# A change to a kernel

A Trainium2 kernel in Tile. Each change is traced through the code before it is run; then its result is given, and at the end why.

## The inputs

From the reference program:

~~~python
kernel_name = 'mk_prb_d1_jaxref_r4_309c20'
def setup_inputs(seed: int=0):
    np.random.seed(seed)
    _w = jnp.asarray
    def _L0_attn_setup():
        import jax, jax.numpy as jnp
        import numpy as np
        B, T, C = (8, 256, 512)
        def wkv(time_decay, time_first, k, v):
            w = -jnp.exp(time_decay)
            u = time_first
            b, t, c = k.shape
            k_t = jnp.transpose(k, (1, 0, 2))
            v_t = jnp.transpose(v, (1, 0, 2))
            def step(carry, kv):
                p, q, o = carry
                kt, vt = kv
                no = jnp.maximum(o, u + kt)
                A = jnp.exp(o - no)
                Bc = jnp.exp(u + kt - no)
                y = (A * p + Bc * vt) / (A * q + Bc)
                no2 = jnp.maximum(w + o, kt)
                A2 = jnp.exp(w + o - no2)
                B2 = jnp.exp(kt - no2)
                return ((A2 * p + B2 * vt, A2 * q + B2, no2), y)
            init = (jnp.zeros((b, c), k.dtype), jnp.zeros((b, c), k.dtype), jnp.full((b, c), -1e+38, k.dtype))
            _, y = jax.lax.scan(step, init, (k_t, v_t))
            return jnp.transpose(y, (1, 0, 2))
        key = jax.random.key(seed)
        k1, k2, k3, k4, k5 = jax.random.split(key, 5)
        x = jax.random.normal(k1, (B, T, C), dtype=jnp.float32)
        W_rvk = jax.random.normal(k2, (3 * C, C), dtype=jnp.float32) / np.sqrt(C).astype(np.float32)
        W_out = jax.random.normal(k3, (C, C), dtype=jnp.float32) / np.sqrt(C).astype(np.float32)
        time_decay = jax.random.normal(k4, (C,), dtype=jnp.float32) * 0.1
        time_first = jax.random.normal(k5, (C,), dtype=jnp.float32) * 0.1
        return {'x': x, 'W_rvk': W_rvk, 'W_out': W_out, 'time_decay': time_decay, 'time_first': time_first}
    _L0_attn_in = _L0_attn_setup()
    def _L0_ffn_setup():
        import jax, jax.numpy as jnp
        import numpy as np
        B, S, H = (2, 512, 512)
        INTER = 256
        N_ROUTED = 8
        ZERO = 4
        TOTAL = N_ROUTED + ZERO
        TOP_K = 2
        SCALE = 1.5
        key = jax.random.key(seed)
        k0, k1, k2, k3, k4, k5 = jax.random.split(key, 6)
        w = 0.02
        return {'hidden_states': jax.random.normal(k0, (B, S, H), jnp.float32), 'classifier_w': jax.random.normal(k1, (TOTAL, H), jnp.float32) * w, 'e_score_correction_bias': jax.random.normal(k2, (TOTAL,), jnp.float32) * w, 'gate_w': jax.random.normal(k3, (N_ROUTED, INTER, H), jnp.float32) * w, 'up_w': jax.random.normal(k4, (N_ROUTED, INTER, H), jnp.float32) * w, 'down_w': jax.random.normal(k5, (N_ROUTED, H, INTER), jnp.float32) * w}
    _L0_ffn_in = _L0_ffn_setup()
    _d = {'L0_attn_x': _L0_attn_in['x'], 'L0_attn_W_rvk': _L0_attn_in['W_rvk'], 'L0_attn_W_out': _L0_attn_in['W_out'], 'L0_attn_time_decay': _L0_attn_in['time_decay'], 'L0_attn_time_first': _L0_attn_in['time_first'], 'L0_ffn_classifier_w': _L0_ffn_in['classifier_w'], 'L0_ffn_e_score_correction_bias': _L0_ffn_in['e_score_correction_bias'], 'L0_ffn_gate_w': _L0_ffn_in['gate_w'], 'L0_ffn_up_w': _L0_ffn_in['up_w'], 'L0_ffn_down_w': _L0_ffn_in['down_w']}
    _x0 = _d['L0_attn_x']
    _d['L0_attn_x'] = jax.random.normal(jax.random.fold_in(jax.random.key(seed), 1), (1, 2048, 512), dtype=_x0.dtype)
    del _x0
    return _d
~~~

## The kernel

This version passes the check below. Parts that the changes do not touch are left out, as marked.

~~~python
from contextlib import ExitStack
import numpy as np
import concourse.bass as bass
import concourse.tile as tile
from concourse import mybir
from concourse._compat import with_exitstack
from concourse.masks import make_identity, make_upper_triangular
F32 = mybir.dt.float32
BF16 = mybir.dt.bfloat16
I32 = mybir.dt.int32
U16 = mybir.dt.uint16
AF = mybir.ActivationFunctionType
ALU = mybir.AluOpType
AX = mybir.AxisListType
SP = mybir.EngineType.SP
P = 128
T = 2048
C = 512
CC = C // P
TB = 512
NTB = T // TB
NJ = TB // P
NT = T // P
E = 8
ET = 12
INTER = 256
IC = INTER // P
SCALE = 1.5
EPS = 1e-5
LOW = -3.0e38
O_INIT = -1.0e38
MIXED = 2
GROUP = 32
TILES = 23
MIXED_AT = (3, 7)
MAX_TILES = 40
FAR = 8192.0
NV = 5
QW = 32
@with_exitstack
def layer(ctx: ExitStack, tc: tile.TileContext, x, w_rvk, w_out, decay, first, cls, ebias, gu, down, out):
    nc = tc.nc
    def pool(name, bufs, **kw):
        return ctx.enter_context(tc.tile_pool(name=name, bufs=bufs, **kw))
    const = pool("const", 1)
    keep = pool("keep", 1)
    xyp = pool("xy", 5)
    ewp = pool("ew", 3)
    gathered = pool("gathered", 2)
    wk1 = pool("wk1", 1)
    rows = pool("rows", 3)
    basep = pool("base", 4)
    rp = pool("route", 1)
    small = pool("small", 2)
    kvp = pool("kv", 5)
    erp = pool("er", 4)
    wk = pool("wk", 2)
    ex_p = pool("exp", 2)
    dram = pool("dram", 1, space=bass.MemoryType.DRAM)
    ps_mm = pool("ps_mm", 2, space=bass.MemoryType.PSUM)
    ps_gu = pool("ps_gu", 2, space=bass.MemoryType.PSUM)
    ps_o = pool("ps_o", 2, space=bass.MemoryType.PSUM)
    ps_tr = pool("ps_tr", 2, space=bass.MemoryType.PSUM)
    xs = dram.tile([T, C], F32, tag="xs", name="xs")
    xt = {}
    def load_x(b):
        if b < 3:
            t = ewp.tile([P, NJ, C], F32, tag="gw", name=f"x{b}")
        else:
            t = xyp.tile([P, NJ, C], F32, tag="xy", name=f"x{b}")
        for j in range(NJ):
            i = b * NJ + j
            nc.sync.dma_start(t[:, j, :], x[i * P : (i + 1) * P, :])
            xt[i] = t[:, j, :]
    wrvk_sb = {}
    def load_w(n):
        wrvk_sb[n] = keep.tile([P, CC, C], F32, tag=f"wrvk{n}", name=f"wrvk{n}")
        nc.sync.dma_start(wrvk_sb[n], w_rvk[n])
    load_x(0)
    load_w(2)
    cls_sb = const.tile([P, CC, QW], F32, tag="cls", name="cls_sb")
# ... lines 82 to 87 left out
    bias_sb = const.tile([P, ET], F32, tag="bias", name="bias_sb")
    nc.sync.dma_start(bias_sb, ebias.partition_broadcast(P))
    wdec = const.tile([P, CC], F32, tag="wdec", name="wdec")
    nc.sync.dma_start(wdec, decay)
    first_sb = const.tile([P, CC], F32, tag="first", name="first_sb")
    nc.sync.dma_start(first_sb, first)
    wout_sb = keep.tile([P, CC, C], F32, tag="wout", name="wout_sb")
    nc.sync.dma_start(wout_sb, w_out)
    def store_xn(b):
        for j in range(NJ):
            i = b * NJ + j
            nc.sync.dma_start(xs[i * P : (i + 1) * P, :], xt[i])
    ones = const.tile([P, P], BF16, tag="ones", name="ones")
    nc.vector.memset(ones, 1.0)
    blank = basep.tile([P, C], F32, tag="base", name="blank")
    nc.gpsimd.memset(blank, 0.0)
    def begin_output():
        nc.gpsimd.tensor_copy(spare[:, 1:2], mx[:, 0:1])
        for b in range(NTB):
            bs = slice(b * TB, (b + 1) * TB)
            nc.gpsimd.dma_start(out[bs, :], x[bs, :])
        nc.gpsimd.dma_start(out[T:, :], blank)
    ident = const.tile([P, P], F32, tag="ident", name="ident")
    make_identity(nc, ident)
    eps_sb = const.tile([P, 2], F32, tag="eps", name="eps_sb")
    nc.gpsimd.memset(eps_sb[:, 0:1], EPS)
    quarters = const.tile([P, ET], F32, tag="quarters", name="quarters")
    nc.gpsimd.tensor_add(quarters, ident[:, 0:ET], ident[:, QW : QW + ET])
    for q in range(2, CC):
        nc.gpsimd.tensor_add(quarters, quarters, ident[:, q * QW : q * QW + ET])
    before = const.tile([P, P], BF16, tag="before", name="before")
    make_upper_triangular(nc, before, 1.0, diag=False)
    rank = const.tile([P, ET], F32, tag="rank", name="rank")
    for n in range(ET):
        nc.gpsimd.memset(rank[:, n : n + 1], float(ET - n))
    def iota(shape, pattern, cm, tag, dt, base=0):
        i32 = rp.tile([P, *shape], I32, tag=f"{tag}_i", name=f"{tag}_i")
        nc.gpsimd.iota(i32, pattern=pattern, base=base, channel_multiplier=cm)
        t = const.tile([P, *shape], dt, tag=tag, name=tag)
        nc.gpsimd.tensor_copy(t, i32)
        return t
    lane = iota([P], [[1, P]], 0, "lane", BF16)
    tiles128 = iota([MAX_TILES], [[P, MAX_TILES]], 0, "tiles128", BF16)
    tiles_f = iota([MAX_TILES], [[P, MAX_TILES]], 0, "tiles_f", F32)
    number = iota([MIXED], [[1, MIXED]], 0, "number", F32, 1)
    expert = iota([E], [[1, E]], 0, "expert", F32)
    tok_j = iota([2, NT], [[0, 2], [1, NT]], 0, "tok_j", BF16, 1)
    tok_p = iota([1], [[0, 1]], 1, "tok_p", F32)
    spare = iota([2], [[0, 2]], 1, "spare", F32, T + P)
    vals = rp.tile([P, 2, NT, NV], BF16, tag="vals", name="vals")
    nc.gpsimd.tensor_copy(vals[:, :, :, 0], tok_j)
    nc.gpsimd.tensor_copy(vals[:, :, :, 1], tok_p.unsqueeze(1).to_broadcast([P, 2, NT]))
    one8 = rp.tile([P, E], F32, tag="one8", name="one8")
    nc.gpsimd.memset(one8, 1.0)
    hotb = rp.tile([P, NT + 1, E], BF16, tag="hotb", name="hotb")
    nc.gpsimd.memset(hotb[:, NT, :], 0.0)
    state = []
    for c in range(CC):
        s = const.tile([P, 5], F32, tag=f"state{c}", name=f"state{c}")
        nc.gpsimd.memset(s, 0.0)
        nc.gpsimd.memset(s[:, 0:1], O_INIT)
        state.append(s)
    nc.scalar.activation(eps_sb[:, 1:2], eps_sb[:, 0:1], AF.Sqrt)
    mv = const.tile([P, NT, 2], F32, tag="mv", name="mv")
    rstd = const.tile([P, NT], F32, tag="rstd", name="rstd")
    shift = const.tile([P, NT], F32, tag="shift", name="shift")
    xnT = {}
    pl = ps_o.tile([P, NT, ET], F32, tag="o", name="pl")
    def norm(b):
        js = slice(b * NJ, (b + 1) * NJ)
        for j in range(NJ):
            i = b * NJ + j
            st = small.tile([P, 6], F32, tag="st", name=f"st{i}")
            nc.vector.bn_stats(st, xt[i])
            nc.vector.bn_aggr(mv[:, i, :], st)
        var = mv[:, js, 1]
        ve = small.tile([P, NJ], F32, tag="ve", name=f"ve{b}")
        nc.vector.tensor_scalar_add(ve, var, EPS)
        sd = small.tile([P, NJ], F32, tag="sd", name=f"sd{b}")
        nc.scalar.activation(sd, var, AF.Sqrt, bias=eps_sb[:, 0:1])
        r0 = small.tile([P, NJ], F32, tag="r0", name=f"r0{b}")
        nc.vector.reciprocal(r0, sd)
        sq = small.tile([P, NJ], F32, tag="sq", name=f"sq{b}")
        nc.vector.tensor_mul(sq, r0, r0)
        nc.vector.tensor_mul(sq, sq, ve)
        nc.vector.tensor_scalar(sq, sq, -0.5, 1.5, ALU.mult, ALU.add)
        nc.vector.tensor_mul(rstd[:, js], r0, sq)
        nc.vector.scalar_tensor_tensor(shift[:, js], mv[:, js, 0], -1.0, rstd[:, js], ALU.mult, ALU.mult)
        for j in range(NJ):
            i = b * NJ + j
            t, r = xt[i], rstd[:, i : i + 1]
            if j % 2 == 0:
                nc.vector.tensor_scalar(t, t, mv[:, i, 0:1], r, ALU.subtract, ALU.mult)
            else:
                nc.scalar.activation(t, t, AF.Identity, bias=shift[:, i : i + 1], scale=r)
        store_xn(b)
    def turn_block(b):
        xnT[b] = xyp.tile([P, CC, TB], F32, tag="xy", name=f"xnT{b}")
        for c in range(CC):
            if c % 2 == 0:
                pt = ps_tr.tile([P, TB], F32, tag="tr", name=f"pt{b}_{c}")
            else:
                pt = ps_gu.tile([P, TB], F32, tag="gu", name=f"pt{b}_{c}")
            for j in range(NJ):
                nc.tensor.transpose(pt[:, j * P : (j + 1) * P], xt[b * NJ + j][:, c * P : (c + 1) * P], ident)
            nc.scalar.copy(xnT[b][:, c, :], pt)
    lgs = {}
    def logits(b):
        lg = ps_tr.tile([P, TB], F32, tag="tr", name=f"lg{b}")
        for c in range(CC):
            nc.tensor.matmul(
                lg[c * QW : (c + 1) * QW, :],
                cls_sb[:, c, :],
                xnT[b][:, c, :],
                start=True,
                stop=True,
                tile_position=(0, c * QW),
            )
        lgs[b] = rows.tile([P, TB], F32, tag="rb", name=f"lgs{b}")
        nc.scalar.copy(lgs[b], lg)
    def add_quarters(b):
        for j in range(NJ):
            nc.tensor.matmul(
                pl[:, b * NJ + j, :], lgs[b][:, j * P : (j + 1) * P], quarters, start=True, stop=True
            )
    yT, kvr = {}, {}
    def project(b, c, parts=(("k", 2), ("v", 1), ("r", 0))):
        n = f"{b}_{c}"
        for name, m in parts:
            ps = ps_mm.tile([P, TB], F32, tag="mm", name=f"p{name}{n}")
            for k in range(CC):
                nc.tensor.matmul(
                    ps,
                    wrvk_sb[m][:, k, c * P : (c + 1) * P],
                    xnT[b][:, k, :],
                    start=(k == 0),
                    stop=(k == CC - 1),
                )
                if k < CC - 1:
                    yield
            t = (erp if name == "r" else kvp).tile([P, TB], F32, tag=name, name=f"{name}{n}")
            if name == "r":
                nc.scalar.activation(t, ps, AF.Exp, scale=-1.0)
            else:
                nc.scalar.copy(t, ps)
            kvr[b, c, name] = t
            yield
    def scan(b, c):
        n = f"{b}_{c}"
        s = state[c]
        w, cf = wdec[:, c : c + 1], cfac[:, c : c + 1]
        k = kvr[b, c, "k"]
        if c == 0:
            yT[b] = xyp.tile([P, CC, TB], F32, tag="xy", name=f"yT{b}")
        obv = wk.tile([P, 3, TB + 1], F32, tag="obv", name=f"obv{n}")
        nc.vector.tensor_copy(obv[:, :, 0:1], s[:, 0:3].unsqueeze(2))
        o, bs, bvs = (obv[:, m, 0:TB] for m in range(3))
        o2, b2, bv = (obv[:, m, 1 : TB + 1] for m in range(3))
        nc.vector.tensor_tensor_scan(o2, w.to_broadcast([P, TB]), k, s[:, 0:1], ALU.add, ALU.max)
        a2 = wk.tile([P, TB], F32, tag="a2", name=f"a2{n}")
        nc.vector.scalar_tensor_tensor(a2, o, w, o2, ALU.add, ALU.subtract)
        nc.vector.tensor_sub(b2, k, o2)
        yield
        nc.scalar.activation(a2, a2, AF.Exp)
        nc.scalar.activation(b2, b2, AF.Exp)
        yield
        v = kvr[b, c, "v"]
        sums = wk1.tile([P, 2, TB], F32, tag="sums", name=f"sums{n}")
        sq, sp = sums[:, 0, :], sums[:, 1, :]
        nc.vector.tensor_tensor_scan(sq, bs, a2, s[:, 3:4], ALU.add, ALU.mult)
        nc.vector.tensor_mul(bv, b2, v)
        nc.vector.tensor_tensor_scan(sp, bvs, a2, s[:, 4:5], ALU.add, ALU.mult)
        er = kvr[b, c, "r"]
        den = wk1.tile([P, TB], F32, tag="den", name=f"den{n}")
        nc.vector.scalar_tensor_tensor(den, b2, cf, sq, ALU.mult, ALU.add)
        nc.vector.scalar_tensor_tensor(den, er, 1.0, den, ALU.add, ALU.mult)
        num = wk.tile([P, TB], F32, tag="a2", name=f"num{n}")
        nc.vector.scalar_tensor_tensor(num, bv, cf, sp, ALU.mult, ALU.add)
        yield
        if b + 1 < NTB:
            nc.gpsimd.tensor_copy(s[:, 0:3].unsqueeze(2), obv[:, :, TB : TB + 1])
            nc.scalar.copy(s[:, 3:5].unsqueeze(2), sums[:, :, TB - 1 : TB])
        nc.vector.reciprocal(den, den)
        nc.vector.tensor_mul(yT[b][:, c, :], num, den)
        yield
    units = [(b, c) for b in range(NTB) for c in range(CC)]
    LEAD = 4
    def whole(gen):
        for _ in gen:
            pass
    def all_products():
        for name, m in (("k", 2), ("v", 1), ("r", 0)):
            for u in range(2):
                yield from project(*units[u], ((name, m),))
        for u in range(2, len(units)):
            yield from project(*units[u])
    products = all_products()
    def fill(n):
        for _ in range(n):
            next(products, None)
    manual = ExitStack()
    manual.enter_context(tc.manual_schedule())
    warm = ps_mm.tile([P, TB], F32, tag="mm", name="warm")
    for _ in range(26):
        nc.tensor.matmul(
            warm, ones, ones.unsqueeze(1).to_broadcast([P, TB // P, P]), start=True, stop=True
        )
    norm(0)
    turn_block(0)
    for b in range(NTB):
        if b + 1 < NTB:
            norm(b + 1)
        fill(1 if b else 2)
        logits(b)
        fill(1 if b else 3)
        if b + 1 < NTB:
            turn_block(b + 1)
        add_quarters(b)
    def wide(tag, n=1):
        shape = [P, NT, ET] if n == 1 else [P, n, NT, ET]
        return rp.tile(shape, F32, tag=tag, name=tag)
    def narrow(tag):
        return rp.tile([P, NT], F32, tag=tag, name=tag)
    def per_expert(a):
        return a.unsqueeze(2).to_broadcast([P, NT, ET])
    def per_tile(a, n=ET):
        return a.unsqueeze(1).to_broadcast([P, NT, n])
    mx = narrow("mx")
    nc.vector.tensor_reduce(mx, pl, AX.X, ALU.max)
    probs = wide("probs")
    nc.vector.tensor_tensor(probs, pl, per_expert(mx), ALU.subtract)
    nc.scalar.activation(probs, probs, AF.Exp)
    nc.scalar.activation(wdec, wdec, AF.Exp)
    begin_output()
    sm = narrow("sm")
# ... lines 323 to 328 left out
    def best(n):
        top = narrow("top")
        nc.vector.tensor_reduce(top, biased, AX.X, ALU.max)
        h = hot[:, n]
        nc.vector.tensor_tensor(h, biased, per_expert(top), ALU.is_equal)
        nc.vector.tensor_tensor(h, h, per_tile(rank), ALU.mult)
        at = narrow("at")
        nc.vector.tensor_reduce(at, h, AX.X, ALU.max)
        nc.vector.tensor_tensor(h, h, per_expert(at), ALU.is_equal)
# ... lines 338 to 340 left out
    nc.vector.tensor_add(hotb[:, :NT, :], hot[:, 0, :, :E], hot[:, 1, :, :E])
    fill(9)
    pc = ps_o.tile([P, NT + 1, E], F32, tag="o", name="pc")
    nc.tensor.matmul(
        pc, ones, hotb[:, NT, :].unsqueeze(1).to_broadcast([P, NT + 1, E]), start=True, stop=False
    )
    for j in range(NT):
        nc.tensor.matmul(
            pc[:, j + 1 :, :],
            ones,
            hotb[:, j, :].unsqueeze(1).to_broadcast([P, NT - j, E]),
            start=False,
            stop=False,
        )
    nc.tensor.matmul(pc, before, hotb, start=False, stop=True)
    hot8 = rp.tile([P, 2, NT, E], F32, tag="hot8", name="hot8")
    nc.vector.tensor_copy(hot8, hot[:, :, :, :E])
    real = rp.tile([P, 2, NT], F32, tag="real", name="real")
    nc.vector.tensor_reduce(real, hot8, AX.X, ALU.add)
    far = rp.tile([P, 2, NT], F32, tag="far", name="far")
    nc.vector.tensor_scalar(far, real, -FAR, FAR, ALU.mult, ALU.add)
    nc.vector.tensor_tensor(hot, hot, probs.unsqueeze(1).to_broadcast([P, 2, NT, ET]), ALU.mult)
    wts = rp.tile([P, 2, NT], F32, tag="wts", name="wts")
    nc.vector.tensor_reduce(wts, hot[:, :, :, :E], AX.X, ALU.add)
    nc.vector.tensor_scalar_mul(wts, wts, 0.5 * SCALE)
    for n in range(3):
        nc.vector.tensor_copy(vals[:, :, :, 2 + n], wts)
        if n < 2:
            nc.vector.tensor_sub(wts, wts, vals[:, :, :, 2 + n])
    def narrow8(tag, dt=F32):
        return rp.tile([P, E], dt, tag=tag, name=tag)
    up_i = narrow8("up_i", I32)
    nc.vector.tensor_scalar(up_i, pc[:, NT, :], GROUP - 1.0, 0.0, ALU.add, ALU.max)
    split_i = const.tile([P, 2, E], I32, tag="split_i", name="split_i")
    nc.vector.tensor_single_scalar(split_i[:, 0, :], up_i, 2 * T - P, ALU.bitwise_and)
    nc.vector.tensor_single_scalar(split_i[:, 1, :], up_i, P - GROUP, ALU.bitwise_and)
    split = rp.tile([P, 2, E], F32, tag="split", name="split")
# ... lines 378 to 381 left out
    turns = rp.tile([P, 2, E], F32, tag="turns", name="turns")
    taken = rp.tile([P, 2, E], F32, tag="taken", name="taken")
# ... lines 384 to 396 left out
    pos = rp.tile([P, NT, E], F32, tag="pos", name="pos")
    nc.vector.tensor_tensor(pos, pc[:, :NT, :], per_tile(base, E), ALU.add)
    there = rp.tile([P, 2, E], F32, tag="there", name="there")
# ... lines 400 to 410 left out
    moved = rp.tile([P, NT, E], F32, tag="moved", name="moved")
# ... lines 412 to 414 left out
    picked = rp.tile([P, 2, NT, E], F32, tag="picked", name="picked")
# ... lines 416 to 418 left out
    slot = rp.tile([P, 2, NT], F32, tag="slot", name="slot")
    nc.vector.tensor_reduce(slot, picked, AX.X, ALU.add)
    slot_i = const.tile([P, 2, NT], I32, tag="slot_i", name="slot_i")
    nc.vector.tensor_copy(slot_i, slot)
    low_i = rp.tile([P, 2, NT], I32, tag="low_i", name="low_i")
    nc.vector.tensor_single_scalar(low_i, slot_i, P - 1, ALU.bitwise_and)
    low = rp.tile([P, 2, NT], BF16, tag="low", name="low")
    nc.vector.tensor_copy(low, low_i)
    high_b = rp.tile([P, 2, NT], BF16, tag="high_b", name="high_b")
    nc.vector.tensor_sub(far, far, low)
    nc.vector.tensor_add(high_b, far, slot)
    def place_tiles():
        later = rp.tile([P, MAX_TILES, E - 1], F32, tag="later", name="later")
        nc.vector.tensor_tensor(
            later,
            tiles_f.unsqueeze(2).to_broadcast([P, MAX_TILES, E - 1]),
            ends[:, : E - 1].unsqueeze(1).to_broadcast([P, MAX_TILES, E - 1]),
            ALU.is_ge,
        )
        which = rp.tile([P, MAX_TILES + 1], F32, tag="which", name="which")
        nc.vector.tensor_reduce(which[:, :MAX_TILES], later, AX.X, ALU.add)
        nc.vector.tensor_scalar_mul(which[:, MAX_TILES:], ends[:, E - 1 :], 1.0 / P)
        which_i = const.tile([P, MAX_TILES + 1], I32, tag="which_i", name="which_i")
        nc.vector.tensor_copy(which_i, which)
        return which_i
    NK = 2 * NT
    lowhot = xyp.tile([P, NK, P], BF16, tag="xy", name="lowhot")
    pi = ps_o.tile([P, NV, MAX_TILES], F32, tag="o", name="pi")
    fill(18)
    for m in range(2):
        ks = slice(m * NT, (m + 1) * NT)
        nc.vector.tensor_tensor(
            lowhot[:, ks, :],
            lane.unsqueeze(1).to_broadcast([P, NT, P]),
            low[:, m].unsqueeze(2).to_broadcast([P, NT, P]),
            ALU.is_equal,
        )
        hh = rp.tile([P, NT, MAX_TILES], BF16, tag="hh", name=f"hh{m}")
        nc.vector.tensor_tensor(
            hh,
            tiles128.unsqueeze(1).to_broadcast([P, NT, MAX_TILES]),
            high_b[:, m].unsqueeze(2).to_broadcast([P, NT, MAX_TILES]),
            ALU.is_equal,
        )
        tok = ewp.tile([P, NT, NV, MAX_TILES], BF16, tag="gw", name=f"tok{m}")
        nc.vector.tensor_tensor(
            tok,
            hh.unsqueeze(2).to_broadcast([P, NT, NV, MAX_TILES]),
            vals[:, m].unsqueeze(3).to_broadcast([P, NT, NV, MAX_TILES]),
            ALU.mult,
        )
        for j in range(NT):
            k = m * NT + j
            nc.tensor.matmul(pi, lowhot[:, k, :], tok[:, j], start=(k == 0), stop=(k == NK - 1))
        if m == 0:
            which_i = place_tiles()
            fill(7)
    nc.vector.tensor_scalar_mul(wdec, wdec, -1.0)
    cfac = const.tile([P, CC], F32, tag="cfac", name="cfac")
    nc.vector.tensor_add(cfac, first_sb, wdec)
    nc.scalar.activation(cfac, cfac, AF.Exp)
    zero = rp.tile([P, 2, NT], F32, tag="zero", name="zero")
    nc.vector.tensor_reduce(zero, hot[:, :, :, E:], AX.X, ALU.add)
    zw = const.tile([P, NT], F32, tag="zw", name="zw")
    nc.vector.tensor_add(zw, zero[:, 0], zero[:, 1])
    nc.vector.tensor_scalar_mul(zw, zw, SCALE)
    pis = rp.tile([P, NV, MAX_TILES], F32, tag="pis", name="pis")
    nc.vector.tensor_copy(pis, pi)
    token = rp.tile([P, MAX_TILES], F32, tag="token", name="token")
    nc.vector.scalar_tensor_tensor(token, pis[:, 0], float(P), pis[:, 1], ALU.mult, ALU.add)
    token_i = const.tile([P, MAX_TILES], I32, tag="token_i", name="token_i")
    nc.vector.tensor_scalar(token_i, token, -float(P), 0.0, ALU.add, ALU.max)
    empty = rp.tile([P, MAX_TILES], F32, tag="empty", name="empty")
    nc.vector.tensor_scalar(empty, token, float(P), spare[:, 0:1], ALU.is_lt, ALU.mult)
    to_i = const.tile([P, MAX_TILES], I32, tag="to_i", name="to_i")
    nc.vector.scalar_tensor_tensor(to_i, token, -float(P), empty, ALU.add, ALU.add)
    wplace = const.tile([P, MAX_TILES], F32, tag="wplace", name="wplace")
    nc.vector.tensor_add(wplace, pis[:, 3], pis[:, 4])
    nc.vector.tensor_add(wplace, wplace, pis[:, 2])
    late = rp.tile([P, 1 + MIXED], F32, tag="late", name="late")
    nc.vector.tensor_single_scalar(late[:, 0:1], tok_p, float(P - GROUP), ALU.is_ge)
    nc.vector.tensor_add(late[:, 1:], token[:, :MIXED], empty[:, :MIXED])
    nc.vector.tensor_scalar(late[:, 1:], late[:, 1:], spare[:, 0:1], late[:, 0:1], ALU.subtract, ALU.mult)
    late_i = const.tile([P, MIXED], I32, tag="late_i", name="late_i")
    nc.vector.tensor_scalar(late_i, late[:, 1:], spare[:, 0:1], -float(P), ALU.add, ALU.add)
    turn8 = rp.tile([P, 2, E], F32, tag="turn8", name="turn8")
    nc.vector.tensor_mul(turn8, turns, taken)
    owns = rp.tile([P, MIXED, 2, E], F32, tag="owns", name="owns")
# ... lines 507 to 515 left out
    owner = rp.tile([P, MIXED, 2], F32, tag="owner", name="owner")
    nc.vector.tensor_reduce(owner, owns, AX.X, ALU.add)
    owner_i = const.tile([P, MIXED, 2], I32, tag="owner_i", name="owner_i")
# ... lines 519 to 521 left out
    for m, at in enumerate(MIXED_AT):
        seq.insert(at, m)
    def column(i):
        return seq[i] if i < TILES else 0
    def is_mixed(i):
        return i < TILES and seq[i] < MIXED
    parts = [(i, h) for i in range(TILES) for h in range(1 + is_mixed(i))]
    ahead = [sum(p[0] < i for p in parts) for i in range(TILES + 1)]
    def gather(i, token=token_i):
        xg = gathered.tile([P, C], F32, tag="xg", name=f"xg{i}")
        nc.gpsimd.indirect_dma_start(
            out=xg,
            out_offset=None,
            in_=xs,
            in_offset=bass.IndirectOffsetOnAxis(ap=token[:, column(i) : column(i) + 1], axis=0),
        )
        st.setdefault(i, {"w": [], "e": [], "d": []})["xg"] = xg
    def fetch(i, h=0, which=None):
# ... lines 540 to 549 left out
        w = ewp.tile([P, CC, 2 * INTER], F32, tag="gw", name=f"gw{i}_{h}")
# ... lines 551 to 554 left out
    def fetch_down(i, h=0):
        d = ewp.tile([P, IC, C], F32, tag="dw", name=f"dw{i}_{h}")
        nc.sync.dma_start(d, down[bass.ds(st[i]["e"][h], 1)].rearrange("o p c n -> p (o c) n"))
        st[i]["d"].append(d)
    fetched = {"w": 0, "d": 0}
    def fetch_parts(what, i):
        while fetched[what] < min(ahead[i] + 3, len(parts)):
            (fetch if what == "w" else fetch_down)(*parts[fetched[what]])
            fetched[what] += 1
    def product(i, out_, lhs, rhs, c, last):
        if not is_mixed(i):
            nc.tensor.matmul(out_, lhs[:, c, :], rhs[0][:, c, :], start=(c == 0), stop=(c == last))
# ... lines 567 to 577 left out
    def turn(i):
        pt = ps_tr.tile([P, CC, P], F32, tag="tr", name=f"px{i}")
        for c in range(CC):
            nc.tensor.transpose(pt[:, c, :], st[i]["xg"][:, c * P : (c + 1) * P], ident)
        xgT = wk1.tile([P, CC, P], F32, tag="xgT", name=f"xgT{i}")
        nc.scalar.copy(xgT, pt)
        st[i]["xgT"] = xgT
    def flip(i):
        xp = wk1.tile([P, 2, C], U16, tag="xp", name=f"xp{i}")
        nc.scalar.copy(xp, st[i]["xg"].bitcast(U16).rearrange("p (c h) -> p h c", h=2))
        xq = ex_p.tile([P, 2 * CC, P], U16, tag="xq", name=f"xq{i}")
        nc.sync.dma_start_transpose(xq, xp.rearrange("p h c -> p (h c)"))
        st[i]["xq"] = xq
    def unite(i):
        xgT = wk1.tile([P, CC, P], F32, tag="xgT", name=f"xgT{i}")
        nc.scalar.copy(
            xgT.bitcast(U16).rearrange("p c (t h) -> p c t h", h=2),
            st[i]["xq"].rearrange("p (h c) t -> p c t h", h=2),
        )
        st[i]["xgT"] = xgT
    def up(i, cs):
        if 0 in cs:
            st[i]["pg"] = ps_gu.tile([P, 2, INTER], F32, tag="gu", name=f"pg{i}")
        pg = st[i]["pg"]
        for c in cs:
            product(i, pg, st[i]["xgT"], st[i]["w"], c, CC - 1)
    def activate(i):
        pg = st[i]["pg"]
        th = wk1.tile([P, INTER], F32, tag="th", name=f"th{i}")
        nc.scalar.activation(th, pg[:, 0, :], AF.Tanh, scale=0.5)
        nc.vector.scalar_tensor_tensor(th, th, 1.0, pg[:, 0, :], ALU.add, ALU.mult)
        act = ex_p.tile([P, INTER], F32, tag="act", name=f"act{i}")
        nc.vector.tensor_mul(act, th, pg[:, 1, :])
        st[i]["act"] = act
    def turn_act(i):
        pt = ps_tr.tile([P, IC, P], F32, tag="tr", name=f"pa{i}")
        for c in range(IC):
            nc.tensor.transpose(pt[:, c, :], st[i]["act"][:, c * P : (c + 1) * P], ident)
        actT = wk1.tile([P, IC, P], F32, tag="ap", name=f"actT{i}")
        nc.scalar.copy(actT, pt)
        st[i]["actT"] = actT
    def flip_act(i):
        ap = wk1.tile([P, 2, INTER], U16, tag="ap", name=f"ap{i}")
        nc.scalar.copy(ap, st[i]["act"].bitcast(U16).rearrange("p (c h) -> p h c", h=2))
        aq = wk1.tile([P, 2 * IC, P], U16, tag="aq", name=f"aq{i}")
        nc.sync.dma_start_transpose(aq, ap.rearrange("p h c -> p (h c)"))
        st[i]["aq"] = aq
    def unite_act(i):
        actT = wk1.tile([P, IC, P], F32, tag="actT", name=f"actT{i}")
        nc.scalar.copy(
            actT.bitcast(U16).rearrange("p c (t h) -> p c t h", h=2),
            st[i]["aq"].rearrange("p (h c) t -> p c t h", h=2),
        )
        st[i]["actT"] = actT
    def finish(i, weight=wplace, to=to_i):
        po = ps_o.tile([P, C], F32, tag="o", name=f"po{i}")
        for c in range(IC):
            product(i, po, st[i]["actT"], st[i]["d"], c, IC - 1)
        yo = rows.tile([P, C], F32, tag="rb", name=f"yo{i}")
        nc.scalar.activation(yo, po, AF.Identity, scale=weight[:, column(i) : column(i) + 1])
        k = column(i)
        def scatter(ps, index):
            nc.gpsimd.indirect_dma_start(
                out=out,
                out_offset=bass.IndirectOffsetOnAxis(ap=index, axis=0),
                in_=yo[ps],
                in_offset=None,
                compute_op=ALU.add,
            )
# ... lines 647 to 652 left out
    held = []
    def scatter_held():
        while held:
            held.pop()()
# ... lines 657 to 670 left out
    def second_half(i, n):
        if i + 1 < n:
            unite(i + 1)
        if i + 2 < n:
            flip(i + 2)
        if i > 1:
            finish(i - 2)
        if i == n - 1:
            finish(i - 1)
        if i > 0:
            fetch_parts("d", i - 1)
    xrows, orows = {}, {}
    def read_xn(b, js=range(NJ)):
        if b >= NTB - 2:
            t = ewp.tile([P, NJ, C], F32, tag="gw", name=f"xrows{b}")
        for j in js:
            i = b * NJ + j
            if b >= NTB - 2:
                xrows[i] = t[:, j, :]
            else:
                xrows[i] = basep.tile([P, C], F32, tag="base", name=f"xrow{i}")
            nc.sync.dma_start(xrows[i], xs[i * P : (i + 1) * P, :])
    def read_out(b):
        t = xyp.tile([P, NJ, C], F32, tag="xy", name=f"orows{b}")
        for j in range(NJ):
            i = b * NJ + j
            orows[i] = t[:, j, :]
            nc.sync.dma_start(orows[i], out[i * P : (i + 1) * P, :])
            nc.vector.scalar_tensor_tensor(
                orows[i], xrows[i], zw[:, i : i + 1], orows[i], ALU.mult, ALU.add
            )
    def attention(b, js=range(NJ)):
        for j in js:
            i = b * NJ + j
            if i < (NTB - 2) * NJ - 2:
                po = ps_tr.tile([P, C], F32, tag="tr", name=f"pw{i}")
            elif j >= 2 if i in orows else j % 2 == 1:
                po = ps_mm.tile([P, C], F32, tag="mm", name=f"pw{i}")
            else:
                po = ps_o.tile([P, C], F32, tag="o", name=f"pw{i}")
            if i == NT - 1:
                for h, ph in enumerate((po, ps_tr.tile([P, C // 2], F32, tag="tr", name="pw_last"))):
                    hs = slice(h * C // 2, (h + 1) * C // 2)
                    for c in range(CC):
                        nc.tensor.matmul(
                            ph[:, : C // 2],
                            yT[b][:, c, j * P : (j + 1) * P],
                            wout_sb[:, c, hs],
                            start=(c == 0),
                            stop=(c == CC - 1),
                        )
                        yield
                    nc.vector.tensor_add(orows[i][:, hs], orows[i][:, hs], ph[:, : C // 2])
                    nc.sync.dma_start(out[i * P : (i + 1) * P, hs], orows[i][:, hs])
                continue
            for c in range(CC):
                nc.tensor.matmul(
                    po,
                    yT[b][:, c, j * P : (j + 1) * P],
                    wout_sb[:, c, :],
                    start=(c == 0),
                    stop=(c == CC - 1),
                )
                yield
            if i in orows:
                nc.vector.tensor_add(orows[i], orows[i], po)
                nc.sync.dma_start(out[i * P : (i + 1) * P, :], orows[i])
            else:
                nc.vector.scalar_tensor_tensor(
                    xrows[i], xrows[i], zw[:, i : i + 1], po, ALU.mult, ALU.add
                )
                nc.gpsimd.dma_start(out[i * P : (i + 1) * P, :], xrows[i], accum_op=ALU.add)
    gather(0)
    gather(1)
    for i in range(2):
        fetch(i)
        fetch_down(i)
        fetched["w"] += 1
        fetched["d"] += 1
    fill(2)
    stages = [scan(*u) for u in units]
    next(stages[0])
    fill(3)
    next(stages[0])
    fill(4)
    next(stages[0])
    flip(0)
    flip(1)
    fill(5)
    next(stages[0])
    gather(2)
    unite(0)
    UNIT = 19.0
    after = {12: (0, 0), 13: (0, 1), 18: (0, 2), 19: (0, 3), 32: (1, 0), 33: (1, 1), 40: (1, 2), 41: (1, 3)}
    groups = 3 * (len(units) - LEAD) - 2 + len(after)
    total = groups * 3.43 + TILES * 5.2
    table = []
    def plan(at, what, *args):
        table.append((at, iter([(what, *args)]) if args else what))
    for u in range(1, len(units)):
        for at in (0, 4, 6, 12):
            plan((u - 1) * UNIT - 7 + at, stages[u])
    one = total / groups / CC
    for m in range(groups):
        if m in after:
            b, j = after[m]
            group = attention(b, [j])
            plan(CC * m * one - 16, read_xn, b, [j])
            plan(CC * (m + 2 - j % 2) * one + 1, group)
        else:
            group = products
        for k in range(CC):
            plan((CC * m + k) * one, group)
    spread = (total - 12) / TILES
    for i in range(TILES):
        plan(4 + spread * i, first_half, i, TILES)
        plan(4 + spread * (i + 0.6), second_half, i, TILES)
    plan(6 + spread * (TILES - 1), read_xn, NTB - 2)
    plan(7 + spread * TILES, read_xn, NTB - 1)
    plan(4 + spread * TILES, turn_act, TILES - 1)
    plan(7 + spread * TILES, finish, TILES - 1)
    for _, work in sorted(table, key=lambda entry: entry[0]):
        todo = next(work, None)
        if todo:
            todo[0](*todo[1:])
    whole(attention(NTB - 2))
    manual.close()
    count = nc.values_load(
        which_i[0:1, MAX_TILES : MAX_TILES + 1],
        min_val=0,
        max_val=MAX_TILES,
        skip_runtime_bounds_check_because="a sum of E counts of at most 16, with 4096 places in all",
    )
    with tc.If(count > TILES):
        with tc.For_i(TILES, MAX_TILES, 1) as i:
# ... lines 806 to 808 left out
            ):
                cols[name] = small.tile([P, 1], dt, tag=f"col_{name}", name=f"col_{name}")
# ... lines 811 to 824 left out
):
    import concourse.bacc as bacc
    from concourse.bass_utils import run_bass_kernel_spmd
    def arr(a):
        return np.asarray(a)
    def rows(w):
        return arr(w).reshape(-1, CC, P).transpose(2, 1, 0)
# ... lines 832 to 846 left out
    for name, a in laid.items():
        a = np.ascontiguousarray(a)
        arrays[f"in_{name}_dram"] = a
        args.append(
            nc.dram_tensor(f"in_{name}_dram", a.shape, mybir.dt.from_np(a.dtype), kind="ExternalInput").ap()
        )
    args.append(nc.dram_tensor("out_0_dram", (T + P, C), F32, kind="ExternalOutput").ap())
# ... lines 854 to 858 left out
~~~

## The check

Each version is built for the chip and then run in the instruction-level simulator with its race detector on. The run must end, and the outputs must be finite and agree with the reference within bounds. A version can fail by a data race, a semaphore race, a deadlock, NaN or inf, wrong values, a read of memory that it has not written, or a refusal by the build. The simulator fills memory that was never written with NaN and refuses most reads of bytes that still belong to an earlier tile. Tile gives a tile its slot at its first write; tiles of one tag take their slots in the order in which the code first writes them, while other ready work may be reordered; a deadlock over slots is found when the kernel is built. The race detector takes semaphore waits and drains, with what follows from them, as order. Queue order serves between TensorE's matmuls and transposes, except in the row-tile case below; on another engine it does not order a compute instruction's write after an earlier compute instruction's read, whatever the distance. It also counts as data races, when nothing orders them, two engines on one PSUM bank and 32-partition quadrant, reads included; two matmuls from different row tiles of one tiling mode into one bank and quadrant; and two Pool instructions in which different Q7 cores both read or both write the same 16 partitions, the cores being counted from each operand's start partition. A wait on an engine's compute instruction covers its earlier compute instructions. Most reads of SBUF or PSUM bytes last written under another tensor's name are refused, padding included.

## Change 1, to the kernel above

~~~diff
--- before.py
+++ after.py
@@ -36,6 +36,7 @@
 MAX_TILES = 40
 FAR = 8192.0
 NV = 5
+HALF = TB // 2
 QW = 32
 @with_exitstack
 def layer(ctx: ExitStack, tc: tile.TileContext, x, w_rvk, w_out, decay, first, cls, ebias, gu, down, out):
@@ -47,20 +48,20 @@
     xyp = pool("xy", 5)
     ewp = pool("ew", 3)
     gathered = pool("gathered", 2)
-    wk1 = pool("wk1", 1)
     rows = pool("rows", 3)
     basep = pool("base", 4)
-    rp = pool("route", 1)
     small = pool("small", 2)
     kvp = pool("kv", 5)
     erp = pool("er", 4)
-    wk = pool("wk", 2)
-    ex_p = pool("exp", 2)
+    sump = pool("sums", 1)
+    five = pool("five", 2)
     dram = pool("dram", 1, space=bass.MemoryType.DRAM)
     ps_mm = pool("ps_mm", 2, space=bass.MemoryType.PSUM)
     ps_gu = pool("ps_gu", 2, space=bass.MemoryType.PSUM)
     ps_o = pool("ps_o", 2, space=bass.MemoryType.PSUM)
     ps_tr = pool("ps_tr", 2, space=bass.MemoryType.PSUM)
+    routing = ExitStack()
+    rp = routing.enter_context(tc.tile_pool(name="route", bufs=1))
     xs = dram.tile([T, C], F32, tag="xs", name="xs")
     xt = {}
     def load_x(b):
@@ -126,17 +127,19 @@
         t = const.tile([P, *shape], dt, tag=tag, name=tag)
         nc.gpsimd.tensor_copy(t, i32)
         return t
-    lane = iota([P], [[1, P]], 0, "lane", BF16)
-    tiles128 = iota([MAX_TILES], [[P, MAX_TILES]], 0, "tiles128", BF16)
+    lane = iota([P, 2], [[1, P], [0, 2]], 0, "lane", BF16)
+    tiles128 = iota([MAX_TILES, 2], [[P, MAX_TILES], [0, 2]], 0, "tiles128", BF16)
     tiles_f = iota([MAX_TILES], [[P, MAX_TILES]], 0, "tiles_f", F32)
     number = iota([MIXED], [[1, MIXED]], 0, "number", F32, 1)
     expert = iota([E], [[1, E]], 0, "expert", F32)
-    tok_j = iota([2, NT], [[0, 2], [1, NT]], 0, "tok_j", BF16, 1)
+    tok_j = iota([2, NT // 2, 2], [[0, 2], [2, NT // 2], [1, 2]], 0, "tok_j", BF16, 1)
     tok_p = iota([1], [[0, 1]], 1, "tok_p", F32)
     spare = iota([2], [[0, 2]], 1, "spare", F32, T + P)
-    vals = rp.tile([P, 2, NT, NV], BF16, tag="vals", name="vals")
-    nc.gpsimd.tensor_copy(vals[:, :, :, 0], tok_j)
-    nc.gpsimd.tensor_copy(vals[:, :, :, 1], tok_p.unsqueeze(1).to_broadcast([P, 2, NT]))
+    vals = rp.tile([P, 2, NT // 2, NV, 2], BF16, tag="vals", name="vals")
+    nc.gpsimd.tensor_copy(vals[:, :, :, 0, :], tok_j)
+    nc.gpsimd.tensor_copy(
+        vals[:, :, :, 1, :], tok_p.unsqueeze(1).unsqueeze(2).to_broadcast([P, 2, NT // 2, 2])
+    )
     one8 = rp.tile([P, E], F32, tag="one8", name="one8")
     nc.gpsimd.memset(one8, 1.0)
     hotb = rp.tile([P, NT + 1, E], BF16, tag="hotb", name="hotb")
@@ -239,12 +242,12 @@
         k = kvr[b, c, "k"]
         if c == 0:
             yT[b] = xyp.tile([P, CC, TB], F32, tag="xy", name=f"yT{b}")
-        obv = wk.tile([P, 3, TB + 1], F32, tag="obv", name=f"obv{n}")
+        obv = wk1.tile([P, 3, TB + 1], F32, tag="obv", name=f"obv{n}")
         nc.vector.tensor_copy(obv[:, :, 0:1], s[:, 0:3].unsqueeze(2))
         o, bs, bvs = (obv[:, m, 0:TB] for m in range(3))
         o2, b2, bv = (obv[:, m, 1 : TB + 1] for m in range(3))
         nc.vector.tensor_tensor_scan(o2, w.to_broadcast([P, TB]), k, s[:, 0:1], ALU.add, ALU.max)
-        a2 = wk.tile([P, TB], F32, tag="a2", name=f"a2{n}")
+        a2 = wk1.tile([P, TB], F32, tag="a2", name=f"a2{n}")
         nc.vector.scalar_tensor_tensor(a2, o, w, o2, ALU.add, ALU.subtract)
         nc.vector.tensor_sub(b2, k, o2)
         yield
@@ -258,33 +261,153 @@
         nc.vector.tensor_mul(bv, b2, v)
         nc.vector.tensor_tensor_scan(sp, bvs, a2, s[:, 4:5], ALU.add, ALU.mult)
         er = kvr[b, c, "r"]
-        den = wk1.tile([P, TB], F32, tag="den", name=f"den{n}")
+        den, num = sq, a2
+        if b + 1 < NTB:
+            nc.vector.tensor_copy(s[:, 3:5].unsqueeze(2), sums[:, :, TB - 1 : TB])
         nc.vector.scalar_tensor_tensor(den, b2, cf, sq, ALU.mult, ALU.add)
         nc.vector.scalar_tensor_tensor(den, er, 1.0, den, ALU.add, ALU.mult)
-        num = wk.tile([P, TB], F32, tag="a2", name=f"num{n}")
         nc.vector.scalar_tensor_tensor(num, bv, cf, sp, ALU.mult, ALU.add)
         yield
         if b + 1 < NTB:
             nc.gpsimd.tensor_copy(s[:, 0:3].unsqueeze(2), obv[:, :, TB : TB + 1])
-            nc.scalar.copy(s[:, 3:5].unsqueeze(2), sums[:, :, TB - 1 : TB])
         nc.vector.reciprocal(den, den)
         nc.vector.tensor_mul(yT[b][:, c, :], num, den)
         yield
+    wsum = {}
+    left, owed = {}, []
+    def weights(m, k):
+        return wrvk_sb[m][:, 2 * k : 2 * k + 2, :]
+    def sum_weights():
+        for n in (2, 3, 4):
+            wsum[n] = sump.tile([P, 2, C], F32, tag=f"T{n}", name=f"T{n}")
+        nc.vector.tensor_sub(wsum[3], weights(1, 1), weights(1, 0))
+        nc.vector.tensor_add(wsum[2], wsum[3], weights(2, 0))
+        nc.vector.tensor_sub(wsum[4], weights(2, 1), wsum[2])
+    def sum_first_weights():
+        wsum[1] = weights(1, 0)
+        nc.vector.tensor_sub(wsum[1], weights(1, 0), weights(2, 0))
+    def part(b, k, t):
+        return xnT[b][:, 2 * k : 2 * k + 2, t * HALF : (t + 1) * HALF]
+    def sum_tokens(b, n):
+        S = {}
+        if b in left:
+            S = left[b]
+        left[b] = S
+        S[n] = sump.tile([P, 2, HALF], F32, tag=f"S{n}", name=f"S{n}_{b}")
+        if n == 1:
+            nc.vector.tensor_add(S[1], part(b, 0, 1), part(b, 1, 1))
+        elif n == 2:
+            nc.vector.tensor_sub(S[2], S[1], part(b, 0, 0))
+        elif n == 3:
+            nc.vector.tensor_sub(S[3], part(b, 0, 0), part(b, 0, 1))
+        else:
+            nc.vector.tensor_sub(S[4], part(b, 1, 0), S[2])
+    def factors(b, n):
+        return {
+            1: lambda: (part(b, 0, 0), weights(2, 0)),
+            2: lambda: (part(b, 1, 0), weights(2, 1)),
+            3: lambda: (left[b][4], weights(1, 1)),
+            4: lambda: (part(b, 1, 1), wsum[4]),
+            5: lambda: (left[b][1], wsum[1]),
+            6: lambda: (left[b][2], wsum[2]),
+            7: lambda: (left[b][3], wsum[3]),
+        }[n]()
+    def seven(b, c):
+        n = f"{b}_{c}"
+        cs = slice(c * P, (c + 1) * P)
+        def bank(pool_, tag, name):
+            return pool_.tile([P, TB], F32, tag=tag, name=f"{name}{n}")
+        def place(pool_, name):
+            kvr[b, c, name] = pool_.tile([P, TB], F32, tag=name, name=f"{name}{n}")
+            return kvr[b, c, name]
+        def multiply(ps, m, begin, end):
+            a, w = factors(b, m)
+            for k in range(2):
+                nc.tensor.matmul(
+                    ps[:, :HALF],
+                    w[:, k, cs],
+                    a[:, k, :],
+                    start=(begin and k == 0),
+                    stop=(end and k == 1),
+                    skip_group_check=True,
+                )
+        def add(dst, src):
+            nc.vector.tensor_add(dst, dst, src)
+        def r_step(k):
+            nc.tensor.matmul(
+                pr, wrvk_sb[0][:, k, cs], xnT[b][:, k, :], start=(k == 0), stop=(k == CC - 1)
+            )
+        def next_sums(ns):
+            if c == CC - 1 and b + 1 < NTB:
+                for m in ns:
+                    owed.append(lambda m=m: sum_tokens(b + 1, m))
+        p1 = bank(ps_mm, "mm", "p1_")
+        multiply(p1, 1, True, False)
+        k = place(kvp, "k")
+        nc.scalar.copy(k[:, :HALF], p1[:, :HALF])
+        yield
+        pr = bank(ps_tr, "tr", "pr")
+        r_step(0)
+        yield
+        emit_owed()
+        r_step(1)
+        yield
+        multiply(p1, 6, False, False)
+        v = place(kvp, "v")
+        nc.scalar.copy(v[:, :HALF], p1[:, :HALF])
+        yield
+        p3 = bank(ps_mm, "mm", "p3_")
+        multiply(p3, 5, True, False)
+        m5 = five.tile([P, HALF], F32, tag="m5", name=f"m5_{n}")
+        nc.scalar.copy(m5, p3[:, :HALF])
+        yield
+        p2 = bank(ps_tr, "tr", "p2_")
+        multiply(p2, 2, True, True)
+        owed.append(lambda: add(k[:, :HALF], p2[:, :HALF]))
+        next_sums((1, 2))
+        yield
+        multiply(p1, 7, False, False)
+        nc.scalar.copy(v[:, HALF:], p1[:, :HALF])
+        next_sums((3,))
+        yield
+        r_step(2)
+        emit_owed()
+        yield
+        r_step(3)
+        r = place(erp, "r")
+        nc.scalar.activation(r, pr, AF.Exp, scale=-1.0)
+        yield
+        multiply(p1, 4, False, True)
+        nc.scalar.copy(k[:, HALF:], p1[:, :HALF])
+        yield
+        multiply(p3, 3, False, True)
+        owed.append(lambda: add(v[:, :HALF], p3[:, :HALF]))
+        owed.append(lambda: add(v[:, HALF:], m5))
+        next_sums((4,))
+        yield
+    def emit_owed(force=False):
+        while owed and (force or not head):
+            owed.pop(0)()
+    head = True
     units = [(b, c) for b in range(NTB) for c in range(CC)]
-    LEAD = 4
+    LEAD = 2
     def whole(gen):
         for _ in gen:
             pass
     def all_products():
         for name, m in (("k", 2), ("v", 1), ("r", 0)):
-            for u in range(2):
+            for u in range(LEAD):
                 yield from project(*units[u], ((name, m),))
-        for u in range(2, len(units)):
-            yield from project(*units[u])
+        for u in range(LEAD, len(units)):
+            yield from seven(*units[u])
+        emit_owed()
     products = all_products()
     def fill(n):
         for _ in range(n):
             next(products, None)
+    def emit(n):
+        for _ in range(n):
+            owed.pop(0)()
     manual = ExitStack()
     manual.enter_context(tc.manual_schedule())
     warm = ps_mm.tile([P, TB], F32, tag="mm", name="warm")
@@ -297,6 +420,10 @@
     for b in range(NTB):
         if b + 1 < NTB:
             norm(b + 1)
+        else:
+            sum_weights()
+            for n in range(1, 5):
+                sum_tokens(0, n)
         fill(1 if b else 2)
         logits(b)
         fill(1 if b else 3)
@@ -363,12 +490,14 @@
     wts = rp.tile([P, 2, NT], F32, tag="wts", name="wts")
     nc.vector.tensor_reduce(wts, hot[:, :, :, :E], AX.X, ALU.add)
     nc.vector.tensor_scalar_mul(wts, wts, 0.5 * SCALE)
+    pairs = wts.rearrange("p m (j a) -> p m j a", a=2)
     for n in range(3):
-        nc.vector.tensor_copy(vals[:, :, :, 2 + n], wts)
+        nc.vector.tensor_copy(vals[:, :, :, 2 + n, :], pairs)
         if n < 2:
-            nc.vector.tensor_sub(wts, wts, vals[:, :, :, 2 + n])
+            nc.vector.tensor_sub(pairs, pairs, vals[:, :, :, 2 + n, :])
     def narrow8(tag, dt=F32):
         return rp.tile([P, E], dt, tag=tag, name=tag)
+    sum_first_weights()
     up_i = narrow8("up_i", I32)
     nc.vector.tensor_scalar(up_i, pc[:, NT, :], GROUP - 1.0, 0.0, ALU.add, ALU.max)
     split_i = const.tile([P, 2, E], I32, tag="split_i", name="split_i")
@@ -442,37 +571,48 @@
         nc.vector.tensor_copy(which_i, which)
         return which_i
     NK = 2 * NT
-    lowhot = xyp.tile([P, NK, P], BF16, tag="xy", name="lowhot")
     pi = ps_o.tile([P, NV, MAX_TILES], F32, tag="o", name="pi")
-    fill(18)
-    for m in range(2):
-        ks = slice(m * NT, (m + 1) * NT)
+    fill(16)
+    H = NT // 2
+    def in_pairs(a, m):
+        return a[:, m].rearrange("p (j a) -> p j a", a=2)
+    tok0 = ewp.tile([P, H, NV, MAX_TILES, 2], BF16, tag="gw", name="tok0")
+    tok1 = ewp.tile([P, H, NV, MAX_TILES, 2], BF16, tag="gw", name="tok1")
+    lowhot = ewp.tile([P, NK // 2, P, 2], BF16, tag="gw", name="lowhot")
+    for m, tok in enumerate((tok0, tok1)):
+        ks = slice(m * H, (m + 1) * H)
         nc.vector.tensor_tensor(
-            lowhot[:, ks, :],
-            lane.unsqueeze(1).to_broadcast([P, NT, P]),
-            low[:, m].unsqueeze(2).to_broadcast([P, NT, P]),
+            lowhot[:, ks],
+            lane.unsqueeze(1).to_broadcast([P, H, P, 2]),
+            in_pairs(low, m).unsqueeze(2).to_broadcast([P, H, P, 2]),
             ALU.is_equal,
         )
-        hh = rp.tile([P, NT, MAX_TILES], BF16, tag="hh", name=f"hh{m}")
+        hh = rp.tile([P, H, MAX_TILES, 2], BF16, tag="hh", name=f"hh{m}")
         nc.vector.tensor_tensor(
             hh,
-            tiles128.unsqueeze(1).to_broadcast([P, NT, MAX_TILES]),
-            high_b[:, m].unsqueeze(2).to_broadcast([P, NT, MAX_TILES]),
+            tiles128.unsqueeze(1).to_broadcast([P, H, MAX_TILES, 2]),
+            in_pairs(high_b, m).unsqueeze(2).to_broadcast([P, H, MAX_TILES, 2]),
             ALU.is_equal,
         )
-        tok = ewp.tile([P, NT, NV, MAX_TILES], BF16, tag="gw", name=f"tok{m}")
         nc.vector.tensor_tensor(
             tok,
-            hh.unsqueeze(2).to_broadcast([P, NT, NV, MAX_TILES]),
-            vals[:, m].unsqueeze(3).to_broadcast([P, NT, NV, MAX_TILES]),
+            hh.unsqueeze(2).to_broadcast([P, H, NV, MAX_TILES, 2]),
+            vals[:, m].unsqueeze(3).to_broadcast([P, H, NV, MAX_TILES, 2]),
             ALU.mult,
         )
         for j in range(NT):
             k = m * NT + j
-            nc.tensor.matmul(pi, lowhot[:, k, :], tok[:, j], start=(k == 0), stop=(k == NK - 1))
+            nc.tensor.matmul(
+                pi,
+                lowhot[:, k // 2, :, k % 2],
+                tok[:, j // 2, :, :, j % 2],
+                start=(k == 0),
+                stop=(k == NK - 1),
+            )
         if m == 0:
-            which_i = place_tiles()
-            fill(7)
+            fill(2)
+    which_i = place_tiles()
+    emit(3)
     nc.vector.tensor_scalar_mul(wdec, wdec, -1.0)
     cfac = const.tile([P, CC], F32, tag="cfac", name="cfac")
     nc.vector.tensor_add(cfac, first_sb, wdec)
@@ -703,7 +843,7 @@
         for j in js:
             i = b * NJ + j
             if i < (NTB - 2) * NJ - 2:
-                po = ps_tr.tile([P, C], F32, tag="tr", name=f"pw{i}")
+                po = ps_o.tile([P, C], F32, tag="o", name=f"pw{i}")
             elif j >= 2 if i in orows else j % 2 == 1:
                 po = ps_mm.tile([P, C], F32, tag="mm", name=f"pw{i}")
             else:
@@ -740,6 +880,9 @@
                     xrows[i], xrows[i], zw[:, i : i + 1], po, ALU.mult, ALU.add
                 )
                 nc.gpsimd.dma_start(out[i * P : (i + 1) * P, :], xrows[i], accum_op=ALU.add)
+    routing.close()
+    wk1 = pool("wk1", 1)
+    ex_p = pool("exp", 2)
     gather(0)
     gather(1)
     for i in range(2):
@@ -747,40 +890,44 @@
         fetch_down(i)
         fetched["w"] += 1
         fetched["d"] += 1
-    fill(2)
+    fill(4)
+    emit(1)
     stages = [scan(*u) for u in units]
     next(stages[0])
-    fill(3)
-    next(stages[0])
+    emit(2)
     fill(4)
-    next(stages[0])
-    flip(0)
-    flip(1)
-    fill(5)
-    next(stages[0])
-    gather(2)
-    unite(0)
-    UNIT = 19.0
-    after = {12: (0, 0), 13: (0, 1), 18: (0, 2), 19: (0, 3), 32: (1, 0), 33: (1, 1), 40: (1, 2), 41: (1, 3)}
-    groups = 3 * (len(units) - LEAD) - 2 + len(after)
+    turn(0)
+    emit(1)
+    head = False
+    DONE = 11 + 9 + 16 + 2 + 8
+    STEPS = 2 * 3 * CC + 11 * (len(units) - LEAD)
+    UNIT = 17.6
+    after = {11: (0, 0), 12: (0, 1), 17: (0, 2), 18: (0, 3), 31: (1, 0), 32: (1, 1), 39: (1, 2), 40: (1, 3)}
+    groups = (STEPS - DONE) // CC + len(after)
     total = groups * 3.43 + TILES * 5.2
     table = []
     def plan(at, what, *args):
         table.append((at, iter([(what, *args)]) if args else what))
+    for at in (0, 3, 9):
+        plan(at, stages[0])
     for u in range(1, len(units)):
         for at in (0, 4, 6, 12):
-            plan((u - 1) * UNIT - 7 + at, stages[u])
+            plan((u - 1) * UNIT + 10 + at, stages[u])
+    plan(2, flip, 1)
+    plan(3, gather, 2)
     one = total / groups / CC
     for m in range(groups):
         if m in after:
             b, j = after[m]
             group = attention(b, [j])
             plan(CC * m * one - 16, read_xn, b, [j])
-            plan(CC * (m + 2 - j % 2) * one + 1, group)
+            plan(CC * (m + 1) * one + 1, group)
         else:
             group = products
         for k in range(CC):
             plan((CC * m + k) * one, group)
+    last = max(set(range(groups)) - set(after))
+    plan(CC * (last + 1) * one + 1, products)
     spread = (total - 12) / TILES
     for i in range(TILES):
         plan(4 + spread * i, first_half, i, TILES)
~~~

### Trace

1. Inventory in diff order.
 - `HALF = 256`. Pools: `wk` goes; `sump`, `five` come; `rp` moves into `routing`; `wk1`, `ex_p` open later.
 - `lane`, `tiles128`, `tok_j`, `vals` get a trailing pair axis.
 - `scan`: `obv`, `a2` in `wk1` with one buffer; `den, num = sq, a2`; the copy into `s[:, 3:5]` moves to VectorE, earlier.
 - `seven` replaces `project` for units 2 to 15; PSUM tags `mm` (p1, p3) and `tr` (pr, p2); deferred VectorE work in `owed`.
 - `sum_weights`, `sum_first_weights` (in place on `wrvk_sb[1]`), `sum_tokens`.
 - Routing: `pairs`, `tok0`, `tok1`, `lowhot` under `gw`; fills 16 and 2; `place_tiles` later.
 - Early `attention` goes to `ps_o`. The start-up and the plan are rewritten.

2. Is the algebra right? Take A11=part(0,0), A12=part(1,0), A21=part(0,1), A22=part(1,1); B11, B21 = k weights, B12, B22 = v weights. S1=A21+A22, S2=S1-A11, S3=A11-A21, S4=A12-S2. T3=B22-B12, T2=T3+B11, T1=B12-B11, `wsum[4]`=B21-T2. First k half: P1+P2. p1 then gains P6 and is copied to v's first half; gains P7, copied to v's second half; gains P4 with its sign already turned, copied to k's second half. p3 is P5 (saved as m5), then P5+P3. The adds give v first = P1+P6+P5+P3 and v second = P1+P6+P7+P5. All four blocks match the seven-product scheme.

3. Does the in-place `nc.vector.tensor_sub(wsum[1], weights(1, 0), weights(2, 0))` spoil a later reader? Loop fills are 5+2+2+2=11; `fill(9)` makes 20. Units 0 and 1 take 8 steps for k and 8 for v, so the last v projection is step 16. T3 was formed at b=3. `factors` never asks for `weights(1, 0)` itself. Closed by that count.

4. PSUM accumulation: p1's first matmul alone has `start`; later ones add. The PSUM page states that first_mm clears the bank's bits and later writes add, and that a synchronised read of a partial sum is allowed. No other group shares p1's bank. The `owed` adds have at most one PSUM input each, within VectorE's rule.

5. Do the head `emit` counts suit `owed` and the slots? `seven` has 11 yields. At step 36, unit 2 is finished and unit 3 has done yield 1: `owed` is k-add, v-add, m5-add. `fill(2)` reaches yield 3: unit 3's pr takes the slot pr2 left after its Exp. `emit(3)` empties the list, freeing p2 and p3 of unit 2. `fill(4)` reaches yield 7: p3 and p2 find slots; `owed` is k-add, sums 1, 2, 3. `emit(1)`, `emit(2)` leave sum 3. `fill(4)` ends unit 3 at step 46, adding v-add, m5-add, sum 4. `turn(0)` has both `tr` slots free. `emit(1)` issues sum 3, and three remain.

6. Steady state: yield 8 emits the k-add and sums 1 to 3; the next unit's yield 3 emits the v-adds and sum 4. p3 of the next unit is first written in its fifth step, p2 in its sixth: both slots are free. S1..S4 have one buffer each; each new sum is queued after the last reader (P5, P6, P7, P3) was issued, and `sum_tokens(b + 1, 4)` comes before the next block's P3.

7. Step total: STEPS=24+154=178, DONE=46, so 132 nexts, 33 groups plus 8 = 41. `total`=260.23, `one`=1.587. The extra `plan` of `products` at 248.5 runs the final `emit_owed()`.

8. Could `scan` read k or v before the deferred add is issued? Unit 13: k ends at slot 132, time 209.5; stage 1 at 221.2; v-adds at 215.8; stage 3 at 227.2. Unit 15: k ends 244.4, stage 1 at 256.4; v-adds 248.5, stage 3 at 262.4. Unit 3: v-adds at 3.2, stage 3 at 51.2. Closed.

9. Opposite bound: r has 4 slots. r(4) at 12.7 against stage 3 of unit 0 at 3; r(6) 47.6 against 33.6; r(8) 95.2 against 68.8; r(15) 242.8 against 192. k and v have 5: k(6) 34.9 against 10; v(6) 39.7 against 16. No write precedes its slot's last reader.

10. `obv`, `a2`, `sums` singly buffered: unit 0 ends at 9, unit 1 starts at 10; later units span 12 of 17.6. `den = sq` overwrites the last column only after `nc.vector.tensor_copy(s[:, 3:5]...)`; `num = a2` follows both scans reading a2.

11. `ps_o` holds two. Pairs of attention overlap for one unit: 76.2–77.2, 114.25–115.25, 203.1–204.1. `finish` falls at 10.48+10.79i: 75.2, 86.0; 107.6, 118.4; 193.9, 204.7. The nearest misses by 0.6, so a third `o` tile is never wanted then. Row 6 holds one slot 247.5–254.9 while the two finishes at 247.9 use the other in turn. Row 7 uses `mm` at 253.9, after all products.

12. `tr`: a tile first written between p2 and yield 8 could be a cycle. Visible users are `turn_block`, `logits`, `turn(0)`, the last `turn_act` at 252.2 and `pw_last` of row 15, all outside. `first_half` is left out, so its calls are not judged.

13. `gw` takes `lowhot`, `tok0`, `tok1` in three slots; 8192 and 6400 B fit 8192. `xy`: x3 and four xnT fill five; yT0 takes x3's slot, yT1 xnT0's, yT2 xnT1's, each finished earlier in code.

14. Pair layout: k//2 = 8m + j//2 and k%2 = j%2 agree with `in_pairs`. The DVE page names three 3-D patterns for this instruction. For `tok` the output is contiguous; hh folds to (8, 5 repeated, 80); vals to (40, 40 repeated, 2). Each fits three dims once adjacent ones are folded. Every pair is written: 0 and 1 by Pool, 2 to 4 by the `pairs` loop.

15. Pool reuse: after `routing.close()`, the printed lines use only const tiles (`token_i`, `to_i`, `wplace`, `zw`, `which_i`). The first accesses in `wk1` and `ex_p` are writes, ordered by Tile against the old tiles.

16. Space, per partition: keep 32768, xy 40960, ew 36864, gathered 4096, rows 6144, base 8192, kv 20480, er 8192, sums 20480, five 2048 = 180224. Const about 4256, small about 576, wk1 20512, exp 6144: 211712 against about 212,800. The old version had 199136 plus at least 13280 of route tiles, leaving under 600 B for unseen tags; even with those, about 12304 past 200000 stays below the limit. The route tiles lie under wk1+exp. It fits, narrowly.

17. Weighing: no fault found. The riskiest new access is `scan`'s read of v, whose halves are completed by deferred adds; `emit_owed()` in the next unit's third step, and the last planned `products`, come before stage 3 each time. Remaining risks are the narrow space and the folding of the pair patterns. The forecast is a pass.

Verdict before the run: it passes the check (chance of passing: 82 in 100).

### Result

The version passed the check. It also gave the right result on a Trainium2 chip.

## Why change 1 passed

A near version deadlocked:

~~~text
DeadlockException: Deadlock detected!
Tile dw19_0_2376 (needed by I-2377, InstDMACopy from kernel.py::697) is waiting for a slot of tag 'dw' of pool 'ew' (bufs=3); all of that tag's slots are held by dw16_0_2156, dw17_0_2233, dw18_0_2314.
Tile po16_2368 (needed by I-2369, InstMatmult from kernel.py::706) is waiting for a slot of tag 'o' of pool 'ps_o' (bufs=2); all of that tag's slots are held by pw4_2319, pw5_2352.
If the tiles on a line above must be live at the same time, raise bufs= for their tag or give some of them another tag.
  line 1001, in kernel: with tile.TileContext(nc) as tc:
~~~

From that version to this one:

~~~diff
--- before.py
+++ after.py
@@ -922,5 +922,5 @@
             group = attention(b, [j])
             plan(CC * m * one - 16, read_xn, b, [j])
-            plan(CC * (m + 2 - j % 2) * one + 1, group)
+            plan(CC * (m + 1) * one + 1, group)
         else:
             group = products
~~~

Attention rows 0 to 5 now take `po = ps_o.tile(...)`, a tag of two slots that `finish` also uses. A row keeps its slot until the fifth step of its generator, which emits the `scalar_tensor_tensor` that reads it. That step's place is set by `plan(CC * (m + 1) * one + 1, group)`.

With `one` about 1.587, pw5 (m = 32) starts at 203.1, pw4 (m = 31) is read out at 204.1, and `finish(16)` comes at 204.7. So po16 finds a slot, by 0.6.

The near version used `m + 2 - j % 2`, so pw4 and pw5 were both read out at 33 · 4 · `one` + 1, about 210.5. At 204.7 they held both slots. That is the second tile line of its message: po16 waits while pw4 and pw5 hold tag `o`. The dw19 line likely follows, since dw16 stays held until `finish(16)` runs.

Pair pw2/pw3 overlapped `finish(8)` at 118.4 too, until 121.6, yet is not named. Likely reason, from printed lines: `finish` reads its PSUM tile on ScalarE, and the next Exp of `scan` is emitted behind that read. Unit 12's Exp comes at 207.6 and the VectorE scans that need it at 209.6, ahead of the late readout at 210.5; unit 7's come at 119.6 and 121.6, the latter 0.006 after the readout. `first_half(19)`, at 209.1, also fell before the late readout, while `first_half(11)`, at 122.7, fell after its own; that body is left out. The rule this suggests is that a slot must be freed by work that does not itself wait behind the tile wanting it.

The trace in hindsight. The forecast was right, and step 11 decided it: it lists the overlaps 76.2–77.2, 114.25–115.25 and 203.1–204.1 against the `finish` times, and its "0.6" recounts as 204.7 less 204.1. That margin is exactly what the near version lacked. Steps 5, 7, 8, 9 and 16 recount for their printed terms (46 steps, 41 groups, 260.23, 211712 bytes); the old route term rests partly on left-out lines.

Step 12 leaves `first_half` unjudged, and step 15 covers printed lines only; step 17 kept doubts over the pattern folding of step 14 and the space of step 16. The passing build and run settle these, and the chip result agrees. The final step ranks the deferred v adds as riskiest, while the near version broke at the `ps_o` slots that step 11 had closed.

To carry over. When a generator's PSUM tile moves to a tag shared with another stage, tabulate when each holder's final read is emitted and check that no new tile of the tag is wanted while all slots await reads emitted later.
